# A change to a kernel

A Trainium2 kernel in raw Bass. Each change is traced through the code before it is run; then its result is given, and at the end why.

## The inputs

The reference program's inputs, by name, type and shape:

~~~text
x: float32 [4, 512, 128]
ctx_1024: float32 [4, 77, 128]
L0_attn_Wq: float32 [128, 128]
L0_attn_Wk: float32 [128, 128]
L0_attn_Wv: float32 [128, 128]
L0_attn_Wo: float32 [128, 128]
L0_xattn_Wq: float32 [128, 128]
L0_xattn_bq: float32 [128]
L0_xattn_Wk: float32 [128, 128]
L0_xattn_bk: float32 [128]
L0_xattn_Wv: float32 [128, 128]
L0_xattn_bv: float32 [128]
L0_xattn_Wo: float32 [128, 128]
L0_xattn_bo: float32 [128]
L0_ffn_gate_w: float32 [8, 128]
L0_ffn_w1: float32 [8, 128, 256]
L0_ffn_w2: float32 [8, 256, 128]
L0_ffn_w3: float32 [8, 128, 256]
L1_attn_Wq: float32 [128, 128]
L1_attn_Wk: float32 [128, 128]
L1_attn_Wv: float32 [128, 128]
L1_attn_Wo: float32 [128, 128]
L1_attn_bo: float32 [128]
L1_attn_proj: float32 [16, 32, 8]
L1_xattn_ln_gamma: float32 [128]
L1_xattn_ln_beta: float32 [128]
L1_xattn_w_q: float32 [128, 1024]
L1_xattn_w_kv: float32 [128, 2048]
L1_xattn_w_out: float32 [1024, 128]
L1_xattn_b_out: float32 [128]
L1_xattn_gate: float32 [1]
L1_ffn_scores: float32 [512, 8]
L1_ffn_expert_weights: float32 [512, 2]
L1_ffn_expert_indices: int32 [512, 2]
L1_ffn_w1: float32 [8, 128, 512]
L1_ffn_w2: float32 [8, 512, 128]
L1_ffn_bias: float32 [128]
L2_attn_Wq: float32 [1024, 128]
L2_attn_Wk: float32 [1024, 128]
L2_attn_Wv: float32 [1024, 128]
L2_attn_pre_proj: float32 [16, 16]
L2_attn_post_proj: float32 [16, 16]
L2_attn_mem_k: float32 [16, 64, 64]
L2_attn_mem_v: float32 [16, 64, 64]
L2_attn_Wout: float32 [128, 1024]
L2_attn_bout: float32 [128]
L2_xattn_w_q: float32 [128, 128]
L2_xattn_b_q: float32 [128]
L2_xattn_w_k: float32 [128, 128]
L2_xattn_b_k: float32 [128]
L2_xattn_w_v: float32 [128, 128]
L2_xattn_b_v: float32 [128]
L2_xattn_w_o: float32 [128, 128]
L2_xattn_b_o: float32 [128]
L2_ffn_wr: float32 [128, 8]
L2_ffn_br: float32 [8]
L2_ffn_w1: float32 [8, 128, 512]
L2_ffn_b1: float32 [8, 512]
L2_ffn_w2: float32 [8, 512, 128]
L2_ffn_b2: float32 [8, 128]
L3_attn_Wq: float32 [128, 128]
L3_attn_bq: float32 [128]
L3_attn_Wk: float32 [128, 128]
L3_attn_bk: float32 [128]
L3_attn_Wv: float32 [128, 128]
L3_attn_bv: float32 [128]
L3_attn_Wo: float32 [128, 128]
L3_attn_bo: float32 [128]
L3_attn_prior_lambda: float32 []
L3_xattn_Wq: float32 [128, 128]
L3_xattn_Wk: float32 [128, 128]
L3_xattn_Wv: float32 [128, 128]
L3_xattn_Wo: float32 [128, 128]
L3_xattn_bo: float32 [128]
L3_ffn_router_w: float32 [8, 128]
L3_ffn_experts_bias: float32 [8]
L3_ffn_w1: float32 [8, 128, 256]
L3_ffn_w3: float32 [8, 128, 256]
L3_ffn_w2: float32 [8, 256, 128]
L3_ffn_sw1: float32 [1, 128, 256]
L3_ffn_sw3: float32 [1, 128, 256]
L3_ffn_sw2: float32 [1, 256, 128]
~~~

## The kernel

This version passes the check below. Parts that the changes do not touch are left out, as marked.

~~~python
from contextlib import ExitStack
import numpy as np
import concourse.bass as bass
from concourse import mybir
F32 = mybir.dt.float32
I32 = mybir.dt.int32
ALU = mybir.AluOpType
ACT = mybir.ActivationFunctionType
AX = mybir.AxisListType.X
P = 128
D = 128
B = 4
S = 512
NT = S // P
NH = 16
SC = 77
E = 8
BANK = 512
# ... lines 19 to 21 left out
def columns(*pieces):
    at, out = 0, {}
# ... lines 24 to 31 left out
FAVOR, NFAVOR = columns(("wq", D), ("wk", D), ("wv", D), ("wo", D), ("proj", 32), ("blk", D * 4), ("blkh", NH * 4))
ATT64, NATT64 = columns(("wq", 1024), ("wk", 1024), ("wv", 1024), ("wo", 1024), ("bq", 8), ("bk", 8),
                        ("gamma", D), ("beta", D), ("gate", 1))
TALK, NTALK = columns(("wq", 1024), ("wk", 1024), ("wv", 1024), ("wo", 1024), ("memk", 512), ("memv", 1024),
# ... lines 36 to 43 left out
ROWS, NROWS = columns(("zero", D), ("x0_bv", D), ("x0_bo", D), ("a1_bo", D), ("x1_bo", D), ("f1_b", D), ("a2_bo", D),
# ... lines 45 to 47 left out
class Core:
    def row(self, name, at=0, n=None):
        c, w = ROWS[name]
        return self.rows[0:1, c + at:c + at + (w if n is None else n)]
    def const(self, name):
        c, w = CONST[name]
        return self.consts[:, c:c + w]
class Chain:
    def __init__(self, engine, sem):
        self.engine, self.sem, self.n = engine, sem, 0
    def done(self, ins):
        ins.then_inc(self.sem, 1)
        self.n += 1
    def wait(self):
        self.engine.wait_ge(self.sem, self.n)
class Step:
    def __init__(self, core, ctx, index, pieces):
        self.core, self.nc, self.ctx, self.index = core, core.nc, ctx, index
        self.pieces = pieces
# ... lines 67 to 69 left out
    def piece(self, name):
        c, w = self.pieces[name]
        return self.w[:, c:c + w]
    def sb(self, name, shape, dt=F32):
        return self.ctx.enter_context(self.nc.sbuf_tensor(f"{name}_{self.index}", shape, dt))
    def ps(self, name, shape):
        return self.ctx.enter_context(self.nc.psum_tensor(f"{name}_{self.index}", shape, F32))
    def sem(self, name):
        s = self.ctx.enter_context(self.nc.semaphore(f"{name}_{self.index}", num=FIRST_SEM + len(self.sems)))
        self.sems.append(s)
        return s
    def end_pass(self):
        nums = sorted(s.num for s in self.sems)
        assert nums == list(range(nums[0], nums[-1] + 1)), nums
        self.nc.all_engine_barrier(sems_to_clear=range(nums[0], nums[-1] + 1))
def begin(core, index, step):
    nc = core.nc
    with nc.Block() as block:
        @block.sync
        def _(sp):
            k = core.order.index(index)
            if k + 1 < len(core.order):
                nxt = core.order[k + 1]
                sp.dma_start(core.arena[nxt % 2][:, 0:WIDTHS[nxt]], core.packed[nxt]).then_inc(core.arrived[nxt % 2], 16)
            sp.wait_ge(core.arrived[index % 2], 16 * (k // 2 + 1))
class Norm:
    def __init__(self, st, affine=False):
        self.st, self.affine = st, affine
        self.xnT = st.sb("xnT", [P, S])
# ... lines 99 to 101 left out
        self.turned = st.sem("ln_turned")
# ... lines 103 to 105 left out
        core = self.st.core
# ... lines 107 to 114 left out
    def normalise(self, dve, chain, src):
        core = self.st.core
        dve.wait_ge(self.rstd_ready, self.round)
        for t in range(NT):
            chain.done(dve.tensor_scalar(core.xn[:, t, :], src[:, t, :], core.ln_mv[:, t, 0:1], core.ln_rstd[:, t:t + 1],
                                         ALU.subtract, ALU.mult))
# ... lines 121 to 136 left out
        core = self.st.core
# ... lines 138 to 149 left out
def normalise_first(core, name):
    with ExitStack() as ctx:
        st = Step(core, ctx, name, {})
        norm = Norm(st)
        done = st.sem("dve_done")
        with core.nc.Block() as block:
            @block.vector
            def _(dve):
                chain = Chain(dve, done)
                norm.statistics(dve, chain, core.X[:, 0])
                norm.normalise(dve, chain, core.X[:, 0])
            @block.gpsimd
            def _(pool):
                norm.gpsimd(pool)
        st.end_pass()
def self_attention(core, index, pieces, rows, rope):
    nc = core.nc
    dh = 8
    scale = float(dh) ** -0.5
    NU = NH * NT
    width = [P * (t + 1) if rope else S for t in range(NT)]
    TURN, KEEP, WEIGH = 4, 4, 8
    NSC, NPR, NPT = 3, 6, 6
    with ExitStack() as ctx:
        st = Step(core, ctx, index, pieces)
        norm = Norm(st)
        QT, KT, VT = st.sb("QT", [P, S]), st.sb("KT", [P, S]), st.sb("VT", [P, S])
        KM = st.sb("KM", [P, NH, S])
# ... lines 178 to 181 left out
        sc = st.sb("sc", [P, NSC, S])
        pr = st.sb("pr", [P, NPR, S])
        PTs = st.sb("PTs", [P, NPT, S])
        low = st.sb("low", [P, NU])
        den, rden = st.sb("den", [P, NH, NT]), st.sb("rden", [P, NH, NT])
        O, OT = st.sb("O", [P, NT, D]), st.sb("OT", [P, S])
        ps_s = st.ps("ps_s", [P, 3, BANK])
        ps_t = st.ps("ps_t", [P, 3, BANK])
        ps_o = st.ps("ps_o", [P, BANK])
# ... lines 191 to 194 left out
        scored, shifted = st.sem("scored"), st.sem("shifted")
        exped, turned, kept_a, kept_v, weighted = (st.sem(n) for n in ("exped", "turned", "kept_a", "kept_v", "weighted"))
        o_ready, o_turned, oT_ready, out_made, v_turned, v_ready = (st.sem(n) for n in (
            "o_ready", "o_turned", "oT_ready", "out_made", "v_turned", "v_ready"))
        ident = core.const("ident")
# ... lines 200 to 202 left out
        else:
            addend_v = addend
            with nc.Block() as block:
                @block.vector
                def _(dve):
                    gauss = st.piece("gauss").rearrange("p (t s) -> p t s", t=NT)
                    for t in range(NT):
                        dve.tensor_scalar(addend[:, t, :], gauss[:, t, :], st.piece("lam"), -1.0, ALU.mult, ALU.mult)
        def kept(engine, u):
            engine.wait_ge(kept_v if u % 2 else kept_a, u // 2 + 1)
        with nc.Fori(0, B) as b:
            with nc.Block() as block:
                @block.gpsimd
                def _(pool):
                    norm.gpsimd(pool)
                @block.tensor
                def _(pe):
# ... lines 220 to 231 left out
                    for step in range(NU + WEIGH):
# ... lines 233 to 242 left out
                        if 0 <= u < NU:
                            t = u % NT
                            pe.wait_ge(exped, u + 1)
# ... lines 246 to 249 left out
                            ins.then_inc(turned, 1)
                        u = step - WEIGH
                        if u >= 0:
# ... lines 253 to 260 left out
                            ins.then_inc(weighted, 1)
                    for t in range(NT):
                        pe.wait_ge(o_ready, t + 1)
                        ins = pe.transpose(ps_m[:, t * P:(t + 1) * P], O[:, t, :], ident)
                    ins.then_inc(o_turned, 1)
                    pe.wait_ge(oT_ready, 1)
# ... lines 267 to 269 left out
                    ins.then_inc(out_made, 1)
                @block.scalar
                def _(act):
                    norm.scalar(act, ps_m)
                    dest = (raw[:, 0, :], raw[:, 1, :]) if rope else (QT[:], KT[:])
                    for n, i in enumerate((1, 0)):
                        act.wait_ge(qkv_made, n + 1)
                        act.activation(dest[i], ps_s[:, i, :], ACT.Identity, bias=st.piece(("bq", "bk")[i])).then_inc(qkv_kept, 1)
                    act.wait_ge(qkv_made, 3)
                    act.activation(VT[:], ps_s[:, 2, :], ACT.Identity, bias=st.piece("bv")).then_inc(qkv_kept, 1)
                    for step in range(NU + KEEP):
                        u = step
                        if u < NU:
                            h, t = divmod(u, NT)
                            act.wait_ge(shifted, u + 1)
                            if u >= NPR:
                                act.wait_ge(turned, u - NPR + 1)
                            act.activation(pr[:, u % NPR, 0:width[t]], sc[:, u % NSC, 0:width[t]], ACT.Exp,
                                           bias=low[:, u:u + 1], scale=-1.0, accum_out=den[:, h, t:t + 1]).then_inc(exped, 1)
                        u = step - KEEP
                        if u >= 0 and u % 2 == 0:
                            act.wait_ge(turned, u + 1)
                            if u >= NPT:
                                act.wait_ge(weighted, u - NPT + 1)
                            n = width[u % NT]
                            act.activation(PTs[:, u % NPT, 0:n], ps_t[:, u % 3, 0:n], ACT.Copy).then_inc(kept_a, 1)
                    act.wait_ge(o_turned, 1)
                    act.activation(OT[:], ps_m[:], ACT.Copy).then_inc(oT_ready, 1)
                @block.vector
                def _(dve):
                    chain = Chain(dve, dve_done)
                    if rope:
                        for n, i in enumerate((1, 0)):
                            dve.wait_ge(qkv_kept, n + 1)
                            chain.done(dve.tensor_tensor((QT, KT)[i][:], raw[:, i, :], st.piece("cos"), ALU.mult))
                            dve.wait_ge(swapped, n + 1)
                            chain.done(dve.tensor_tensor(rot[:, i, :], ps_t[:, i, :], st.piece("sin"), ALU.mult))
                        chain.wait()
                        chain.done(dve.tensor_tensor(KT[:], KT[:], rot[:, 1, :], ALU.add))
                        dve.tensor_tensor(QT[:], QT[:], rot[:, 0, :], ALU.add).then_inc(keys_ready, 1)
                        chain.wait()
                    else:
                        dve.wait_ge(qkv_kept, 2)
                    def mask_keys(h):
                        dve.tensor_scalar(KM[:, h, :], KT[:], core.const("head8")[:, h:h + 1], -scale, ALU.mult,
                                          ALU.mult).then_inc(keys_ready, 1)
                    mask_keys(0)
                    mask_keys(1)
                    dve.wait_ge(v_turned, 1)
                    dve.tensor_copy(Vt[:].rearrange("p t d -> p (t d)"), ps_m[:]).then_inc(v_ready, 1)
                    for step in range(NU + KEEP):
                        u = step
                        if u < NU:
                            h, t = divmod(u, NT)
                            if t == 0 and h + 2 < NH:
                                mask_keys(h + 2)
                            dve.wait_ge(scored, u + 1)
                            if u >= NSC:
                                dve.wait_ge(exped, u - NSC + 1)
                            dve.tensor_tensor_reduce(sc[:, u % NSC, 0:width[t]], ps_s[:, u % 3, 0:width[t]],
                                                     addend_v[:, t, 0:width[t]], 1.0, BIG, ALU.add, ALU.min,
                                                     low[:, u:u + 1]).then_inc(shifted, 1)
                        u = step - KEEP
                        if u >= 0 and u % 2 == 1:
                            dve.wait_ge(turned, u + 1)
                            if u >= NPT:
                                dve.wait_ge(weighted, u - NPT + 1)
                            n = width[u % NT]
                            dve.tensor_copy(PTs[:, u % NPT, 0:n], ps_t[:, u % 3, 0:n]).then_inc(kept_v, 1)
                        if step == NU - 8:
                            norm.next_statistics(dve, chain, b)
                        if step == NU - 4:
                            norm.next_normalise(dve, chain, b)
                    dve.wait_ge(exped, NU)
                    chain.done(dve.reciprocal(rden[:].rearrange("p h t -> p (h t)"), den[:].rearrange("p h t -> p (h t)")))
                    chain.wait()
                    dve.wait_ge(weighted, NU)
                    ov = O[:].rearrange("p t (h d) -> p t h d", h=NH)
                    pv = ps_o[:].rearrange("p (t h d) -> p t h d", t=NT, h=NH)
                    for t in range(NT):
                        dve.tensor_tensor(ov[:, t], pv[:, t], rden[:, :, t].unsqueeze(2).to_broadcast([P, NH, dh]),
                                          ALU.mult).then_inc(o_ready, 1)
                    dve.wait_ge(out_made, 1)
                    x = core.X[:, b].rearrange("p t d -> p (t d)")
                    dve.tensor_tensor(x, ps_s[:, 0, :], x, ALU.add)
            st.end_pass()
def cross_attention(core, index, pieces, rows, dh):
    nc = core.nc
# ... lines 358 to 399 stand in the diff
                def _(pool):
# ... lines 401 to 562 stand in the diff
    gated = "w3" in pieces
    NE = pieces["w1"][1] // (256 if gated else 512)
    H = pieces["w1"][1] // NE
    NK = H // P
    given = routing == "given"
    passes = 1 if given else B
    picks = {"softmax2": 2, "top2softmax": 2, "argmax": 1, "given": 0}[routing]
    with ExitStack() as ctx:
        st = Step(core, ctx, index, pieces)
        norm = Norm(st)
        hT = st.sb("hT", [P, 2, NK, S])
        act_h = st.sb("act_h", [P, 2, S])
        logit = st.sb("logit", [P, NT, 15])
        top = st.sb("top", [P, NT, 8])
        hit = st.sb("hit", [P, NT, 15])
        e_x = st.sb("e_x", [P, NT, E])
        small = st.sb("small", [P, 3, NT])
        cw = st.sb("cw", [P, NT, NE])
        idx = st.sb("idx", [P, NT, 2])
        cw2 = st.sb("cw2", [P, NT, E])
        ps_r = st.ps("ps_r", [P, BANK])
        ps_a = st.ps("ps_a", [P, 2, BANK])
        ps_g = st.ps("ps_g", [P, 2, BANK])
        ps_y = st.ps("ps_y", [P, 2, BANK])
        dve_done = st.sem("dve_done")
        routed, lx_ready, ex_ready, up_made, act_made, hid_ready, down_made, added = (st.sem(n) for n in (
            "routed", "lx_ready", "ex_ready", "up_made", "act_made", "hid_ready", "down_made", "added"))
        begin(core, index, st)
        def w_up(name, e, k):
            c, _ = pieces[name]
            return st.w[:, c + (e * NK + k) * P:c + (e * NK + k + 1) * P]
        with nc.Fori(0, passes) as b:
            with nc.Block() as block:
                @block.gpsimd
                def _(pool):
                    norm.gpsimd(pool, 0 if given else 1)
                @block.tensor
                def _(pe):
                    norm.tensor(pe, ps_r)
                    pe.wait_ge(norm.xnT_ready, 1)
                    if not given:
                        c, _ = pieces["router"]
                        for t in range(NT):
                            bias = {"argmax": "f2_br", "top2softmax": "f3_br"}.get(routing)
                            ins = pe.matmul(ps_r[:, t * E:(t + 1) * E], norm.xnT[:, t * P:(t + 1) * P], st.w[:, c:c + E],
                                            start=True, stop=bias is None)
                            if bias:
                                ins = pe.matmul(ps_r[:, t * E:(t + 1) * E], core.ones[:, :], core.row(bias), start=False, stop=True)
                        ins.then_inc(routed, 1)
                    def up(e, k):
# ... lines 613 to 615 left out
                        ins = pe.matmul(ps_a[:, i % 2, :], w_up("w1", e, k), norm.xnT[:], start=True, stop=True)
                        if gated:
                            ins = pe.matmul(ps_g[:, i % 2, :], w_up("w3", e, k), norm.xnT[:], start=True, stop=True)
                        ins.then_inc(up_made, 1)
                    def down(e):
                        pe.wait_ge(hid_ready, (e + 1) * NK)
                        if e >= 2:
                            pe.wait_ge(added, NT * (e - 1))
# ... lines 624 to 638 left out
                def _(act):
                    norm.scalar(act, ps_r)
                    if routing in ("softmax2", "top2softmax"):
                        act.wait_ge(lx_ready, 1)
                        act.activation(e_x[:], e_x[:], ACT.Exp).then_inc(ex_ready, 1)
                    for e in range(NE):
                        for k in range(NK):
                            i = e * NK + k
                            act.wait_ge(up_made, i + 1)
                            if gated:
                                if i >= 2:
                                    act.wait_ge(hid_ready, i - 1)
                                act.activation(act_h[:, i % 2, :], ps_a[:, i % 2, :], ACT.Silu).then_inc(act_made, 1)
                            else:
                                if e >= 2:
                                    act.wait_ge(down_made, e - 1)
                                bias = st.piece("b1")[:, i:i + 1] if "b1" in pieces else 0.0
                                act.activation(hT[:, e % 2, k, :], ps_a[:, i % 2, :], ACT.Gelu, bias=bias).then_inc(hid_ready, 1)
                @block.vector
                def _(dve):
# ... lines 659 to 661 left out
                    if given:
                        wt = st.piece("weights").rearrange("p (t k) -> p t k", t=NT)
                        chain.done(dve.tensor_copy(idx[:], core.indices[:]))
                        chain.wait()
# ... lines 666 to 668 left out
                        chain.wait()
                        chain.done(dve.tensor_tensor(cw[:], cw[:], cw2[:], ALU.add))
                        chain.wait()
# ... lines 672 to 742 left out
        if given:
            with nc.Block() as block:
                @block.tensor
                def _(pe):
                    pe.matmul(ps_r[:, 0:D], core.ones[:, :], core.row("f1_b"), start=True, stop=True).then_inc(routed, 1)
                @block.vector
                def _(dve):
                    dve.wait_ge(routed, 1)
                    x = core.X[:].rearrange("p b t d -> p (b t) d")
                    dve.tensor_tensor(x, ps_r[:, 0:D].unsqueeze(1).to_broadcast([P, B * NT, D]), x, ALU.add)
# ... lines 753 to 755 left out
def favor_attention(core, index):
    nc = core.nc
    pieces = FAVOR
    dh, M = 8, 32
# ... lines 760 to 762 left out
    with ExitStack() as ctx:
        st = Step(core, ctx, index, pieces)
        norm = Norm(st)
# ... lines 766 to 772 left out
        mx, cc = st.sb("mx", [P, 2, NT, NH]), st.sb("cc", [P, 2, NT, NH])
        phT = st.sb("phT", [P, 2, NF, P])
        KV = st.sb("KV", [P, NF, D + NH])
        rden = st.sb("rden", [P, NT, NH])
        O, OT = st.sb("O", [P, NT, D]), st.sb("OT", [P, S])
# ... lines 778 to 780 left out
        ps_t = st.ps("ps_t", [P, BANK])
        ps_o = st.ps("ps_o", [P, 2, BANK])
# ... lines 783 to 785 left out
        shifted, exped, phi_ready, kv_made, kv_kept, kv_ready = (st.sem(n) for n in (
            "shifted", "exped", "phi_ready", "kv_made", "kv_kept", "kv_ready"))
        q_turned, qT_ready, weighted, o_ready, o_turned, oT_ready, out_made = (st.sem(n) for n in (
            "q_turned", "qT_ready", "weighted", "o_ready", "o_turned", "oT_ready", "out_made"))
        ident = core.const("ident")
        begin(core, index, st)
        with nc.Block() as block:
            @block.vector
            def _(dve):
                for h in range(NH):
                    dve.tensor_scalar(proj[:, h, :], st.piece("proj"), core.const("head8")[:, h:h + 1], None, ALU.mult)
                for t in range(NT):
                    dve.memset(V1[:, t, D:D + 1], 1.0)
        with nc.Fori(0, B) as b:
            with nc.Block() as block:
                @block.gpsimd
                def _(pool):
                    norm.gpsimd(pool)
                @block.tensor
                def _(pe):
# ... lines 806 to 859 left out
                def _(act):
                    norm.scalar(act, ps_t)
                    scale = float(dh) ** -0.5
# ... lines 863 to 883 left out
                def _(dve):
                    chain = Chain(dve, dve_done)
                    dve.wait_ge(n_made, 1)
                    def shift(u):
                        i, t = divmod(u, NT)
                        dve.wait_ge(f_made, u + 1)
                        f = ps_f[:, u % 2, :].rearrange("p (h m) -> p h m", h=NH)
                        chain.done(dve.tensor_reduce(mx[:, i, t, :], f, AX, ALU.max))
                        chain.wait()
                        chain.done(dve.scalar_tensor_tensor(cc[:, i, t, :], ps_n[:, u * NH:(u + 1) * NH], 0.5, mx[:, i, t, :],
                                                            ALU.mult, ALU.add))
                        chain.wait()
                        if u >= 2:
                            dve.wait_ge(exped, u - 1)
                        dve.tensor_tensor(sh[:, u % 2, :].rearrange("p (h m) -> p h m", h=NH), f,
                                          cc[:, i, t, :].unsqueeze(2).to_broadcast([P, NH, M]), ALU.subtract).then_inc(shifted, 1)
# ... lines 900 to 930 left out
def talking_attention(core, index):
    nc = core.nc
    pieces = TALK
    dh, NM, TOP = 64, 64, 64
    NJ = NH * dh // P
    Q = 64
    R = 8
# ... lines 938 to 940 left out
    scale = float(dh) ** -0.5
    ROUNDS = TOP // 8
    STEPS = 1 + ROUNDS + ROUNDS - 1 + 1
    NDT = 5
# ... lines 945 to 954 left out
    with ExitStack() as ctx:
        st = Step(core, ctx, index, pieces)
        norm = Norm(st)
        QB = st.sb("QB", [P, 2, NJ, 2, Q])
        KT = st.sb("KT", [P, NJ, S])
        spare = core.arena[(index + 1) % 2][:, NATT8:ARENA]
        V = spare[:, 0:NT * NJ * P].rearrange("p (t n) -> p t n", t=NT)
        W = spare[:, NT * NJ * P:NT * NJ * P + 2 * (NM + S)].rearrange("p (a n) -> p a n", a=2)
        S1 = spare[:, NT * NJ * P + 2 * (NM + S):NT * NJ * P + 4 * (NM + S)].rearrange("p (a n) -> p a n", a=2)
        at = NT * NJ * P + 4 * (NM + S)
        post = spare[:, at:at + 4 * P].rearrange("p (a n) -> p a n", a=4)
        OT = spare[:, at + 4 * P:at + 4 * P + NJ * Q].rearrange("p (j s) -> p j s", j=NJ)
# ... lines 967 to 970 left out
        top = st.sb("top", [P, 4, ROUNDS, 8])
        nb = st.sb("nb", [P, 4])
        den, rden = st.sb("den", [P, 2]), st.sb("rden", [P, 4])
        AT = st.sb("AT", [P, NC, NH, Q])
        ps_t = st.ps("ps_t", [P, 2, BANK])
        ps_m = st.ps("ps_m", [P, 2, BANK])
        ps_c = st.ps("ps_c", [P, 2, BANK])
        ps_o = st.ps("ps_o", [P, BANK])
        ps_x = st.ps("ps_x", [P, BANK])
        dve_done = st.sem("dve_done")
        made, kept, qk_made, st_kept, turned, s_kept, mixed, m_kept = (st.sem(n) for n in (
            "made", "kept", "qk_made", "st_kept", "turned", "s_kept", "mixed", "m_kept"))
        step = (st.sem("step_even"), st.sem("step_odd"))
        nb_ready, exped, chosen, cleared, post_ready, back, at_kept = (st.sem(n) for n in (
            "nb_ready", "exped", "chosen", "cleared", "post_ready", "back", "at_kept"))
        weighted, oT_ready, out_made, added, q_made, q_kept = (st.sem(n) for n in (
            "weighted", "oT_ready", "out_made", "added", "q_made", "q_kept"))
        ident = core.const("ident")
# ... lines 989 to 995 left out
            def _(dve):
                dve.memset(QB[:], 0.0)
# ... lines 998 to 1078 left out
                    def turn(g):
                        q, k = divmod(g, NG)
                        cs = chunks(q)
                        pe.wait_ge(st_kept, st_before(q + 1))
                        if g >= 1:
                            pe.wait_ge(s_kept, 2 * g)
                        for c in cs:
                            r = rows_of(q, c)
                            out = ps_t[:, 1, 0:NM] if c == NT else ps_t[:, 0, c * P:c * P + r]
                            ins = pe.transpose(out, ST[0:r, q % 2, c, k].rearrange("p h r -> p (h r)"), ident[0:r, 0:r])
                        ins.then_inc(turned, 1)
# ... lines 1090 to 1300 left out
    core = Core()
    core.nc = nc
    core.order = list(SUBLAYERS)
    core.packed = {i: ins[f"w{i}"] for i in core.order}
    with ExitStack() as ctx:
        def sb(name, shape, dt=F32):
            return ctx.enter_context(nc.sbuf_tensor(name, shape, dt))
        core.X = sb("X", [P, B, NT, D])
        core.ln_stats, core.ln_mv = sb("ln_stats", [P, NT, 6]), sb("ln_mv", [P, NT, 2])
        core.ln_var, core.ln_rstd = sb("ln_var", [P, NT]), sb("ln_rstd", [P, NT])
        core.xn = sb("xn", [P, NT, D])
        core.consts = sb("consts", [P, NCONST])
        core.rows = sb("rows", [1, NROWS])
        core.ones = sb("ones", [1, P])
        core.ctxT = sb("ctxT", [P, B, SC])
        core.indices = sb("indices", [P, NT, 2], I32)
        core.arena = [sb("arena_even", [P, ARENA]), sb("arena_odd", [P, ARENA])]
        core.arrived = [ctx.enter_context(nc.semaphore("arrived_even")), ctx.enter_context(nc.semaphore("arrived_odd"))]
# ... lines 1319 to 1322 left out
            def _(sp):
                first = core.order[0]
                sp.dma_start(core.X[:].rearrange("p b t d -> p (b t d)"), ins["x"]).then_inc(loaded, 16)
                sp.dma_start(core.consts[:], ins["consts"]).then_inc(loaded, 16)
                sp.dma_start(core.arena[first % 2][:, 0:WIDTHS[first]], core.packed[first]).then_inc(core.arrived[first % 2], 16)
                sp.dma_start(core.rows[:], ins["rows"]).then_inc(loaded, 16)
                sp.dma_start(core.ctxT[:].rearrange("p b s -> p (b s)"), ins["ctxT"]).then_inc(loaded, 16)
                sp.dma_start(core.indices[:].rearrange("p t k -> p (t k)"), ins["indices"]).then_inc(loaded, 16)
                sp.wait_ge(loaded, 5 * 16)
            @block.vector
            def _(dve):
                dve.memset(core.ones[:], 1.0)
# ... lines 1335 to 1339 left out
            def _(sp):
                sp.dma_start(out, core.X[:].rearrange("p b t d -> p (b t d)")).then_inc(stored, 16)
                sp.wait_ge(stored, 16)
# ... lines 1343 to 1390 left out
    for period, weight, sigma in ((1.0, 0.8, 0.5), (30.0, 0.4, 2.0)):
# ... lines 1392 to 1399 left out
    def att(prefix, names, bq=None, bk=None, bv=None):
# ... lines 1401 to 1416 left out
    ins = {
        "w0": _pack(SELF_ROPE, {**att("L0_attn_", cap), **rope}),
        "w1": _pack(ATT8, att("L0_xattn_", cap, "bq", "bk")),
        "w2": _pack(FF0, {"w1": up(a["L0_ffn_w1"]), "w3": up(a["L0_ffn_w3"]), "w2": down(a["L0_ffn_w2"]),
                          "router": a["L0_ffn_gate_w"].T}),
        "w3": _pack(FAVOR, {**att("L1_attn_", cap), "proj": a["L1_attn_proj"].transpose(0, 2, 1).reshape(P, 32),
# ... lines 1423 to 1429 left out
                           "wo": tiles(a["L2_attn_Wout"].T),
# ... lines 1431 to 1442 left out
    rows = np.zeros((1, NROWS), np.float32)
# ... lines 1444 to 1458 left out
    ins = {k: nc.dram_tensor(f"{k}_dram", v.shape, mybir.dt.from_np(v.dtype), kind="ExternalInput").ap()
           for k, v in used.items()}
# ... lines 1461 to 1464 left out
~~~

## The check

Each version is built for the chip and then run in the instruction-level simulator with its race detector on. The run must end, and the outputs must be finite and agree with the reference within bounds. A version can fail by a data race, a semaphore race, a deadlock, NaN or inf, wrong values, a read of memory that it has not written, or a refusal by the build. The simulator fills memory that was never written with NaN and refuses most reads of bytes that still belong to an earlier tile.

## Change 1, to the kernel above

~~~diff
--- before.py
+++ after.py
@@ -358,42 +358,96 @@
     NJ = NH * dh // P
     scale = float(dh) ** -0.5
     wide = dh == 64
-    G = 4
+    G, HU = 4, NH // 2
+    NU = 2 * NT
+    NB = 2 if wide else 3
+    n_v = min(BANK, NJ * P)
+    NV = NJ * P // n_v
     head_mask = "head64" if wide else "head8"
+    def turns_o(u):
+        return wide or u % 2 == 1
+    program = []
+    for r in range(NU + 4):
+        for kind, u in (("scores", r), ("out", r - 4), ("turn", r - 1), ("turn_o", r - 3), ("weigh", r - 2)):
+            if 0 <= u < NU and (kind != "out" or u % 2 == 1) and (kind != "turn_o" or turns_o(u)):
+                program.append((kind, u))
+    uses = [(kind, u, g) for kind, u in program if kind in ("out", "turn", "turn_o") for g in range(2 if kind == "turn" else 1)]
+    use_no = {use: n for n, use in enumerate(uses)}
     with ExitStack() as ctx:
         st = Step(core, ctx, index, pieces)
         norm = Norm(st, affine=wide)
-        cT = st.sb("cT", [P, SC])
         QT = st.sb("QT", [P, NJ, S])
-        KM = st.sb("KM", [P, NH, SC])
-        V = st.sb("V", [SC, NJ * P])
-        sc = st.sb("sc", [P, 2, NH, SC])
-        pr = st.sb("pr", [P, 2, NH, SC])
-        PTs = st.sb("PTs", [SC, 2, NH, P])
-        mx, den, rden = st.sb("mx", [P, NT, NH]), st.sb("den", [P, NT, NH]), st.sb("rden", [P, NT, NH])
-        O, OT = st.sb("O", [P, 2, NJ * P]), st.sb("OT", [P, 2, NJ, P])
+        KM = st.sb("KM", [P, B, NH, SC])
+        V = st.sb("V", [SC, B, NJ * P])
+        sc = st.sb("sc", [P, 2, HU, SC])
+        pr = st.sb("pr", [P, 3, HU, SC])
+        PTs = st.sb("PTs", [SC, 3, HU, P])
+        mx, den, rden = (st.sb(n, [P, NU, HU]) for n in ("mx", "den", "rden"))
+        O, OT = st.sb("O", [P, 4, HU * dh]), st.sb("OT", [P, 2, NJ, P])
         gate = st.sb("gate", [P, 1])
         ps_s = st.ps("ps_s", [P, 4, BANK])
-        ps_t = st.ps("ps_t", [P, 2, BANK])
-        ps_o = st.ps("ps_o", [P, 2, BANK])
+        ps_t = st.ps("ps_t", [P, NB, BANK])
+        ps_o = st.ps("ps_o", [P, 2 if wide else 1, BANK])
         dve_done = st.sem("dve_done")
-        ctx_ready, q_made, q_kept, k_made, k_kept, v_made, v_kept = (st.sem(n) for n in (
-            "ctx_ready", "q_made", "q_kept", "k_made", "k_kept", "v_made", "v_kept"))
-        scored, shifted, exped, summed, turned, kept = (st.sem(n) for n in (
-            "scored", "shifted", "exped", "summed", "turned", "kept"))
+        k_made, k_kept, v_made, v_kept = (st.sem(n) for n in ("k_made", "k_kept", "v_made", "v_kept"))
+        q_made, q_kept_a, q_kept_v = (st.sem(n) for n in ("q_made", "q_kept_a", "q_kept_v"))
+        scored, shifted, exped, summed, turned, kept_a, kept_v = (st.sem(n) for n in (
+            "scored", "shifted", "exped", "summed", "turned", "kept_a", "kept_v"))
         weighted, o_ready, o_turned, oT_ready, out_made, added = (st.sem(n) for n in (
             "weighted", "o_ready", "o_turned", "oT_ready", "out_made", "added"))
         ident = core.const("ident")
         begin(core, index, st)
-        if wide:
-            with nc.Block() as block:
-                @block.scalar
-                def _(act):
-                    act.activation(gate[:], st.piece("gate"), ACT.Tanh)
         def weight(name, j):
             c, _ = pieces[name]
             return st.w[:, c + j * P:c + (j + 1) * P]
-        NO = max(1, NJ // 4)
+        with nc.Block() as block:
+            @block.tensor
+            def _(pe):
+                for j in range(NJ):
+                    if j >= NB:
+                        pe.wait_ge(k_kept, (j - NB + 1) * (NH // NJ))
+                    pe.matmul(ps_t[:, j % NB, 0:B * SC], weight("wk", j), core.ctxT[:].rearrange("p b s -> p (b s)"),
+                              start=True, stop=True).then_inc(k_made, 1)
+                c, _ = pieces["wv"]
+                for i in range(B * NV):
+                    b, j = divmod(i, NV)
+                    if i >= 4:
+                        pe.wait_ge(v_kept, i - 3)
+                    pe.matmul(ps_s[0:SC, i % 4, 0:n_v], core.ctxT[:, b], st.w[:, c + j * n_v:c + (j + 1) * n_v], start=True, stop=False)
+                    pe.matmul(ps_s[0:SC, i % 4, 0:n_v], core.ones[:, 0:SC], core.row(rows["bv"], j * n_v, n_v),
+                              start=False, stop=True).then_inc(v_made, 1)
+            @block.scalar
+            def _(act):
+                if wide:
+                    act.activation(gate[:], st.piece("gate"), ACT.Tanh)
+                for i in range(B * NV):
+                    b, j = divmod(i, NV)
+                    act.wait_ge(v_made, i + 1)
+                    act.activation(V[:, b, j * n_v:(j + 1) * n_v], ps_s[0:SC, i % 4, 0:n_v], ACT.Copy).then_inc(v_kept, 1)
+            @block.vector
+            def _(dve):
+                for j in range(NJ):
+                    dve.wait_ge(k_made, j + 1)
+                    for h in range(j * (NH // NJ), (j + 1) * (NH // NJ)):
+                        dve.tensor_scalar(KM[:, :, h, :], ps_t[:, j % NB, 0:B * SC].rearrange("p (b s) -> p b s", b=B),
+                                          st.piece("bk")[:, j:j + 1], core.const(head_mask)[:, h:h + 1],
+                                          ALU.add, ALU.mult).then_inc(k_kept, 1)
+        st.end_pass()
+        def freed(engine, n):
+            kind, u, g = uses[n]
+            if kind == "turn":
+                engine.wait_ge((kept_a, kept_v)[g], u + 1)
+            elif kind == "turn_o":
+                engine.wait_ge(oT_ready, turns_before(u) + 1)
+            else:
+                engine.wait_ge(added, u // 2 + 1)
+        def turns_before(u):
+            return u if wide else u // 2
+        def bank_s(u):
+            return ps_s[:, 2 * (u % 2):2 * (u % 2) + 2, 0:G * SC].rearrange("p g (h s) -> p g h s", h=G)
+        def outputs(u):
+            return ps_o[:, u % 2, :] if wide else ps_o[:, 0, (u % 4) * HU * dh:(u % 4 + 1) * HU * dh]
+        n_o = 2 if wide else 4
         with nc.Fori(0, B) as b:
             with nc.Block() as block:
                 @block.gpsimd
@@ -401,162 +455,150 @@
                     norm.gpsimd(pool, 2 if wide else 1)
                 @block.tensor
                 def _(pe):
-                    pe.wait_ge(ctx_ready, 1)
-                    for j in range(NJ):
-                        if j >= 2:
-                            pe.wait_ge(k_kept, (j - 1) * (NH // NJ))
-                        pe.matmul(ps_o[:, j % 2, 0:SC], weight("wk", j), cT[:], start=True, stop=True).then_inc(k_made, 1)
-                    n = min(BANK, NJ * P)
-                    c, _ = pieces["wv"]
-                    for j in range(NJ * P // n):
-                        pe.matmul(ps_s[0:SC, j, 0:n], cT[:], st.w[:, c + j * n:c + (j + 1) * n], start=True, stop=False)
-                        pe.matmul(ps_s[0:SC, j, 0:n], core.ones[:, 0:SC], core.row(rows["bv"], j * n, n),
-                                  start=False, stop=True).then_inc(v_made, 1)
                     norm.tensor(pe, ps_t[:, 0, :])
                     pe.wait_ge(norm.xnT_ready, 1)
                     for j in range(NJ):
-                        if j >= 2:
-                            pe.wait_ge(q_kept, j - 1)
-                        pe.matmul(ps_s[:, 2 + j % 2, :], weight("wq", j), norm.xnT[:], start=True, stop=True).then_inc(q_made, 1)
-                    pe.wait_ge(k_kept, NH)
-                    pe.wait_ge(v_kept, NJ * P // n)
-                    pe.wait_ge(q_kept, NJ)
-                    def scores(t):
-                        if t >= 1:
-                            pe.wait_ge(shifted, t)
-                        for g in range(NH // G):
+                        if j >= 4:
+                            pe.wait_ge((q_kept_a, q_kept_v)[j % 2], (j - 4) // 2 + 1)
+                        pe.matmul(ps_s[:, j % 4, :], weight("wq", j), norm.xnT[:], start=True, stop=True).then_inc(q_made, 1)
+                    pe.wait_ge(q_kept_a, (NJ + 1) // 2)
+                    if wide:
+                        pe.wait_ge(q_kept_v, NJ // 2)
+                    def bank(kind, u, g=0):
+                        n = use_no[kind, u, g]
+                        if n >= NB:
+                            freed(pe, n - NB)
+                        return n % NB
+                    for kind, u in program:
+                        t, half = divmod(u, 2)
+                        if kind == "scores":
+                            if u >= 2:
+                                pe.wait_ge(shifted, u - 1)
+                            for g in range(2):
+                                h0 = half * HU + g * G
+                                at = 2 * (u % 2) + g
+                                if wide:
+                                    for h in range(h0, h0 + G):
+                                        ins = pe.matmul(ps_s[:, at, (h % G) * SC:(h % G + 1) * SC], QT[:, h // 2, t * P:(t + 1) * P],
+                                                        KM[:, b, h, :], start=True, stop=True)
+                                else:
+                                    ins = pe.matmul(ps_s[:, at, 0:G * SC], QT[:, 0, t * P:(t + 1) * P],
+                                                    KM[:, b, h0:h0 + G, :].rearrange("p h s -> p (h s)"), start=True, stop=True)
+                            ins.then_inc(scored, 1)
+                        elif kind == "turn":
+                            pe.wait_ge(exped, u + 1)
+                            for g in range(2):
+                                at = bank("turn", u, g)
+                                for h in range(G):
+                                    ins = pe.transpose(ps_t[0:SC, at, h * P:(h + 1) * P], pr[:, u % 3, g * G + h, :], ident)
+                                ins.then_inc(turned, 1)
+                        elif kind == "weigh":
+                            pe.wait_ge(kept_a, u + 1)
+                            pe.wait_ge(kept_v, u + 1)
+                            if u >= n_o:
+                                pe.wait_ge(o_ready, u - n_o + 1)
+                            for h in range(HU):
+                                at = (half * HU + h) * dh
+                                ins = pe.matmul(outputs(u)[:, h * dh:(h + 1) * dh], PTs[:, u % 3, h, :],
+                                                V[:, b, at:at + dh], start=True, stop=True)
+                            ins.then_inc(weighted, 1)
+                        elif kind == "turn_o":
+                            pe.wait_ge(o_ready, u + 1)
+                            at = bank("turn_o", u)
                             if wide:
-                                for h in range(g * G, (g + 1) * G):
-                                    ins = pe.matmul(ps_s[:, g, (h % G) * SC:(h % G + 1) * SC], QT[:, h // 2, t * P:(t + 1) * P],
-                                                    KM[:, h, :], start=True, stop=True)
+                                for j in range(4):
+                                    ins = pe.transpose(ps_t[:, at, j * P:(j + 1) * P], O[:, u % 4, j * P:(j + 1) * P], ident)
                             else:
-                                ins = pe.matmul(ps_s[:, g, 0:G * SC], QT[:, 0, t * P:(t + 1) * P],
-                                                KM[:, g * G:(g + 1) * G, :].rearrange("p h s -> p (h s)"), start=True, stop=True)
-                        ins.then_inc(scored, 1)
-                    def turn(t):
-                        pe.wait_ge(exped, t + 1)
-                        for g in range(NH // G):
-                            i = t * 4 + g
-                            if i >= 2:
-                                pe.wait_ge(kept, i - 1)
-                            for h in range(g * G, (g + 1) * G):
-                                ins = pe.transpose(ps_t[0:SC, i % 2, (h % G) * P:(h % G + 1) * P], pr[:, t % 2, h, :], ident)
-                            ins.then_inc(turned, 1)
-                    def weigh(t):
-                        pe.wait_ge(kept, 4 * (t + 1))
-                        if t >= 1:
-                            pe.wait_ge(o_ready, t)
-                        for h in range(NH):
-                            at = h * dh
-                            ins = pe.matmul(ps_o[:, at // BANK, at % BANK:at % BANK + dh], PTs[:, t % 2, h, :],
-                                            V[:, at:at + dh], start=True, stop=True)
-                        ins.then_inc(weighted, 1)
-                    def project(t):
-                        pe.wait_ge(o_ready, t + 1)
-                        if t >= 1:
-                            pe.wait_ge(added, t)
-                        pe.wait_ge(kept, min(4 * (t + 2), 4 * NT))
-                        for g in range(NO):
-                            for j in range(g * 4, min((g + 1) * 4, NJ)):
-                                ins = pe.transpose(ps_t[:, g, (j % 4) * P:(j % 4 + 1) * P], O[:, t % 2, j * P:(j + 1) * P], ident)
-                        ins.then_inc(o_turned, 1)
-                        pe.wait_ge(oT_ready, t + 1)
-                        for j in range(NJ):
-                            pe.matmul(ps_t[:, 0, 0:D], OT[:, t % 2, j, :], weight("wo", j), start=(j == 0), stop=False)
-                        pe.matmul(ps_t[:, 0, 0:D], core.ones[:, :], core.row(rows["bo"]), start=False, stop=True).then_inc(out_made, 1)
-                    scores(0)
-                    for t in range(NT + 1):
-                        if t < NT:
-                            if t >= 2:
-                                pe.wait_ge(added, t - 1)
-                            turn(t)
-                            if t + 1 < NT:
-                                scores(t + 1)
-                            weigh(t)
-                        if t >= 1:
-                            if t < NT:
-                                pe.wait_ge(kept, 4 * (t + 1))
-                            project(t - 1)
+                                both = O[:, u % 4 - 1:u % 4 + 1, :].rearrange("p u n -> p (u n)")
+                                ins = pe.transpose(ps_t[:, at, 0:P], both, ident)
+                            ins.then_inc(o_turned, 1)
+                        else:
+                            at = bank("out", u)
+                            pe.wait_ge(oT_ready, turns_before(u) + 1)
+                            for j in range(NJ):
+                                pe.matmul(ps_t[:, at, 0:D], OT[:, t % 2, j, :], weight("wo", j), start=(j == 0), stop=False)
+                            pe.matmul(ps_t[:, at, 0:D], core.ones[:, :], core.row(rows["bo"]), start=False, stop=True).then_inc(out_made, 1)
                 @block.scalar
                 def _(act):
-                    act.activation(cT[:], core.ctxT[:, b], ACT.Copy).then_inc(ctx_ready, 1)
-                    n = min(BANK, NJ * P)
-                    for j in range(NJ * P // n):
-                        act.wait_ge(v_made, j + 1)
-                        act.activation(V[:, j * n:(j + 1) * n], ps_s[0:SC, j, 0:n], ACT.Copy).then_inc(v_kept, 1)
                     norm.scalar(act, ps_t[:, 0, :])
-                    for j in range(NJ):
+                    for j in range(0, NJ, 2):
                         act.wait_ge(q_made, j + 1)
-                        act.activation(QT[:, j, :], ps_s[:, 2 + j % 2, :], ACT.Identity, bias=st.piece("bq")[:, j:j + 1]).then_inc(q_kept, 1)
-                    for t in range(NT + 1):
-                        if t < NT:
-                            act.wait_ge(shifted, t + 1)
-                            if t >= 2:
-                                act.wait_ge(turned, 4 * (t - 1))
-                                act.wait_ge(summed, t - 1)
-                            act.activation(pr[:, t % 2], sc[:, t % 2], ACT.Exp, scale=scale).then_inc(exped, 1)
-                            for g in range(NH // G):
-                                act.wait_ge(turned, 4 * t + g + 1)
-                                if t >= 2:
-                                    act.wait_ge(weighted, t - 1)
-                                act.activation(PTs[:, t % 2, g * G:(g + 1) * G, :].rearrange("p h s -> p (h s)"),
-                                               ps_t[0:SC, (4 * t + g) % 2, :], ACT.Copy).then_inc(kept, 1)
-                        if t >= 1:
-                            act.wait_ge(o_turned, t)
-                            for g in range(NO):
-                                m = min(4, NJ)
-                                ins = act.activation(OT[:, (t - 1) % 2, g * 4:g * 4 + m, :].rearrange("p j s -> p (j s)"),
-                                                     ps_t[:, g, 0:m * P], ACT.Copy)
-                            ins.then_inc(oT_ready, 1)
+                        act.activation(QT[:, j, :], ps_s[:, j % 4, :], ACT.Identity, bias=st.piece("bq")[:, j:j + 1]).then_inc(q_kept_a, 1)
+                    for r in range(NU + 4):
+                        u = r - 1
+                        if 0 <= u < NU:
+                            act.wait_ge(turned, 2 * u + 1)
+                            if u >= 3:
+                                act.wait_ge(weighted, u - 2)
+                            act.activation(PTs[:, u % 3, 0:G, :].rearrange("p h s -> p (h s)"),
+                                           ps_t[0:SC, use_no["turn", u, 0] % NB, :], ACT.Copy).then_inc(kept_a, 1)
+                        u = r
+                        if u < NU:
+                            act.wait_ge(shifted, u + 1)
+                            if u >= 3:
+                                act.wait_ge(turned, 2 * (u - 2))
+                                act.wait_ge(summed, u - 2)
+                            act.activation(pr[:, u % 3], sc[:, u % 2], ACT.Exp, scale=scale).then_inc(exped, 1)
+                        u = r - 3
+                        if 0 <= u < NU and turns_o(u):
+                            act.wait_ge(o_turned, turns_before(u) + 1)
+                            if u // 2 >= 2:
+                                act.wait_ge(out_made, u // 2 - 1)
+                            m = 4 if wide else 1
+                            j = (u % 2) * 4 if wide else 0
+                            act.activation(OT[:, (u // 2) % 2, j:j + m, :].rearrange("p j s -> p (j s)"),
+                                           ps_t[:, use_no["turn_o", u, 0] % NB, 0:m * P], ACT.Copy).then_inc(oT_ready, 1)
                 @block.vector
                 def _(dve):
                     chain = Chain(dve, dve_done)
-                    for j in range(NJ):
-                        dve.wait_ge(k_made, j + 1)
-                        for h in range(j * (NH // NJ), (j + 1) * (NH // NJ)):
-                            dve.tensor_scalar(KM[:, h, :], ps_o[:, j % 2, 0:SC], st.piece("bk")[:, j:j + 1],
-                                              core.const(head_mask)[:, h:h + 1], ALU.add, ALU.mult).then_inc(k_kept, 1)
                     if wide:
                         norm.second(dve, chain)
-                    def shift(t):
-                        dve.wait_ge(scored, t + 1)
-                        v = ps_s[:, :, 0:G * SC].rearrange("p g (h s) -> p g h s", h=G)
-                        chain.done(dve.tensor_reduce(mx[:, t, :].rearrange("p (g h) -> p g h", g=NH // G), v, AX, ALU.max))
-                        chain.wait()
-                        if t >= 2:
-                            dve.wait_ge(exped, t - 1)
-                        top = mx[:, t, :].rearrange("p (g h) -> p g h", g=NH // G).unsqueeze(3).to_broadcast([P, NH // G, G, SC])
-                        dve.tensor_tensor(sc[:, t % 2].rearrange("p (g h) s -> p g h s", g=NH // G), v, top,
-                                          ALU.subtract).then_inc(shifted, 1)
-                    def normalise(t):
-                        dve.wait_ge(exped, t + 1)
-                        dve.tensor_reduce(den[:, t, :], pr[:, t % 2], AX, ALU.add).then_inc(summed, 1)
-                        dve.wait_ge(summed, t + 1)
-                        chain.done(dve.reciprocal(rden[:, t, :], den[:, t, :]))
-                        chain.wait()
-                        dve.wait_ge(weighted, t + 1)
-                        if t >= 2:
-                            dve.wait_ge(o_turned, t - 1)
-                        src = ps_o[:].rearrange("p c n -> p (c n)")[:, 0:NJ * P].rearrange("p (h d) -> p h d", h=NH)
-                        dve.tensor_tensor(O[:, t % 2].rearrange("p (h d) -> p h d", h=NH), src,
-                                          rden[:, t, :].unsqueeze(2).to_broadcast([P, NH, dh]), ALU.mult).then_inc(o_ready, 1)
-                    shift(0)
-                    for t in range(NT + 1):
-                        if t + 1 < NT:
-                            shift(t + 1)
-                        if t < NT:
-                            normalise(t)
-                        if t == 1:
+                    for j in range(1, NJ, 2):
+                        dve.wait_ge(q_made, j + 1)
+                        dve.tensor_scalar(QT[:, j, :], ps_s[:, j % 4, :], st.piece("bq")[:, j:j + 1], None, ALU.add).then_inc(q_kept_v, 1)
+                    for r in range(NU + 4):
+                        u = r
+                        if u < NU:
+                            dve.wait_ge(scored, u + 1)
+                            top = mx[:, u, :].rearrange("p (g h) -> p g h", g=2)
+                            chain.done(dve.tensor_reduce(top, bank_s(u), AX, ALU.max))
+                            chain.wait()
+                            if u >= 2:
+                                dve.wait_ge(exped, u - 1)
+                            dve.tensor_tensor(sc[:, u % 2].rearrange("p (g h) s -> p g h s", g=2), bank_s(u),
+                                              top.unsqueeze(3).to_broadcast([P, 2, G, SC]), ALU.subtract).then_inc(shifted, 1)
+                        u = r - 1
+                        if 0 <= u < NU:
+                            dve.wait_ge(turned, 2 * u + 2)
+                            if u >= 3:
+                                dve.wait_ge(weighted, u - 2)
+                            dve.tensor_copy(PTs[:, u % 3, G:HU, :].rearrange("p h s -> p (h s)"),
+                                            ps_t[0:SC, use_no["turn", u, 1] % NB, :]).then_inc(kept_v, 1)
+                            dve.tensor_reduce(den[:, u, :], pr[:, u % 3], AX, ALU.add).then_inc(summed, 1)
+                        u = r - 4
+                        if 0 <= u < NU and u % 2 == 1:
+                            x = core.X[:, b, u // 2, :]
+                            at = use_no["out", u, 0] % NB
+                            dve.wait_ge(out_made, u // 2 + 1)
+                            if wide:
+                                dve.scalar_tensor_tensor(x, ps_t[:, at, 0:D], gate[:], x, ALU.mult, ALU.add).then_inc(added, 1)
+                            else:
+                                dve.tensor_tensor(x, ps_t[:, at, 0:D], x, ALU.add).then_inc(added, 1)
+                        u = r - 2
+                        if 0 <= u < NU:
+                            dve.wait_ge(summed, u + 1)
+                            chain.done(dve.reciprocal(rden[:, u, :], den[:, u, :]))
+                            chain.wait()
+                            dve.wait_ge(weighted, u + 1)
+                            if u >= 4:
+                                dve.wait_ge(o_turned, u - 3 if wide else (u - 4) // 2 + 1)
+                            dve.tensor_tensor(O[:, u % 4, :].rearrange("p (h d) -> p h d", h=HU),
+                                              outputs(u).rearrange("p (h d) -> p h d", h=HU),
+                                              rden[:, u, :].unsqueeze(2).to_broadcast([P, HU, dh]), ALU.mult).then_inc(o_ready, 1)
+                        if r == 3:
                             norm.next_statistics(dve, chain, b)
-                        if t == 2:
+                        if r == 5:
                             norm.next_normalise(dve, chain, b)
-                        if t >= 1:
-                            x = core.X[:, b, t - 1, :]
-                            dve.wait_ge(out_made, t)
-                            if wide:
-                                dve.scalar_tensor_tensor(x, ps_t[:, 0, 0:D], gate[:], x, ALU.mult, ALU.add).then_inc(added, 1)
-                            else:
-                                dve.tensor_tensor(x, ps_t[:, 0, 0:D], x, ALU.add).then_inc(added, 1)
             st.end_pass()
 def feed_forward(core, index, pieces, routing):
     nc = core.nc
~~~

### Trace

**Step 1, the diff in order.**
- Constants: `HU = 8`, `NU = 8` units of half the heads, `NB` = 2 if wide else 3, `n_v`, `NV`. New tables `program`, `uses` and `use_no` hand out the banks of `ps_t`.
- Buffers: `cT` goes. `KM` and `V` gain a B axis. `sc`, `pr`, `PTs`, `mx`, `den`, `rden`, `O` and `OT` are resized to half-head units with 2, 3 or 4 slots.
- PSUM: `ps_s` 4 banks, `ps_t` NB, `ps_o` 2 or 1.
- Semaphores: `ctx_ready`, `q_kept` and `kept` go. `q_kept_a`, `q_kept_v`, `kept_a` and `kept_v` come.
- A preamble block makes K and V for all B, followed by `st.end_pass()`.
- Helpers `freed`, `turns_before`, `bank_s`, `outputs` are added.
- The tensor, scalar and vector bodies in the Fori become round-based.

**Step 2, capacity and shapes.** PSUM: wide 4+2+2 = 8 banks, narrow 4+3+1 = 8 banks. Both fit. The K matmul writes B*SC = 308 columns, V writes 512 or 128, and scores write 4*77 = 308 per bank. All are at most 512. SBUF for the wide step: the listed large buffers go from about 78 KB to about 93 KB per partition. `ARENA` is left out, so the total cannot be formed.

**Step 3, the preamble.** Wide: j=0,1 use banks 0,1. At j=2 PE waits `k_kept` >= (2-2+1)*2 = 2, which DVE gives after both heads of j=0. At j=7 it waits 12, after j=5. For V, i=4 waits `v_kept` >= 1 and i=7 waits 4; `ps_s` slot i%4 has then been read. `KM` and `V` are written here for every b before the loop. DVE reads `ps_t`, ACT reads `ps_s`, so their banks are disjoint. `ps_t` is read as `p b s` with b outer, which matches `core.ctxT` flattened. The `end_pass` barrier separates this block from the loop and clears the semaphores. Closed.

**Step 4, Q projection.** Wide: j=4 waits `q_kept_a` >= 1, j=5 waits `q_kept_v` >= 1, j=7 waits `q_kept_v` >= 2. Before scores, PE waits 4 and 4. Narrow: `q_kept_a` >= 1 and no vector wait, and `range(1, 1, 2)` is empty. These counts agree.

**Step 5, the `ps_t` table for wide.** The program order inside a round is scores(r), out(r-4) if odd, turn(r-1), turn_o(r-3), weigh(r-2). The use numbers come out as:
- r=1: turn0 = 0,1
- r=2: turn1 = 2,3
- r=3: turn2 = 4,5; turn_o0 = 6
- r=4: turn3 = 7,8; turn_o1 = 9
- r=5: out1 = 10; turn4 = 11,12; turn_o2 = 13
- r=6: turn5 = 14,15; turn_o3 = 16
- r=7: out3 = 17; turn6 = 18,19

With NB = 2, use n waits for the release of use n-2.

**Step 6, wide rounds 1 to 4.** Does everything move?
- r=2: uses 2,3 wait `kept_a` >= 1 and `kept_v` >= 1, given by ACT and DVE in their round 1.
- r=3: uses 4,5 wait `kept_a`, `kept_v` >= 2 (round 2). Use 6 waits `kept_a` >= 3 (ACT round 3, which needs `turned` >= 5; use 4 gives it).
- turn_o0 waits `o_ready` >= 1, which DVE gives in round 2 after `weighted` >= 1.
- r=4: use 7 waits `kept_v` >= 3 (DVE round 3, `turned` >= 6). Use 8 waits `oT_ready` >= 1, from ACT round 3 after `o_turned` >= 1.
- Use 9 waits `kept_a` >= 4, ACT round 4, `turned` >= 7 and `weighted` >= 1. turn_o1 waits `o_ready` >= 2, DVE round 3 with `weighted` >= 2, which was issued in PE round 3.

All are met.

**Step 7, wide round 5.** PE: scores5 waits `shifted` >= 4, met. out1 is use 10 and waits on use 8 = turn3 g1, `kept_v` >= 4, given by DVE round 4 after `turned` >= 8. It then waits `oT_ready` >= turns_before(1)+1 = 2, given by ACT round 4. `out_made` becomes 1. turn4 g0, use 11, waits on use 9 (turn_o1), `oT_ready` >= 2, met, and `turned` becomes 9.

turn4 g1, use 12, waits on use 10, which is out1: `engine.wait_ge(added, u // 2 + 1)`, so `added` >= 1.

Who gives `added` = 1? Only DVE, in the branch `u = r - 4` at r=5 (u=1). In that same round DVE first executes the branch `u = r - 1`, with u=4: `dve.wait_ge(turned, 2 * u + 2)`, so `turned` >= 10. `turned` = 10 comes only from turn4 g1. PE waits for `added` >= 1 before issuing it, and DVE waits for `turned` >= 10 before the addition.

**Step 8, can anything break the cycle?** ACT raises neither `added` nor `turned`. Its round 5 passes `turned` >= 9, then stops at `o_turned` >= 3, when it needs later work from PE. The `end_pass` clear means no old value of `added` is present. Each engine follows its written order, so no schedule avoids the cycle. It needs only `wide`, that is dh == 64, for which `ATT64` with its `gate` piece exists. The sublayer list is left out, but the pieces show that the wide form is meant to be used.

**Step 9, the narrow table, NB = 3.** Uses: turn0..turn2 = 0..5; r=4: turn3 = 6,7, turn_o1 = 8; r=5: out1 = 9, turn4 = 10,11; r=6: turn5 = 12,13, turn_o3 = 14; r=7: out3 = 15, turn6 = 16,17; r=8: turn7 = 18,19. Use 11 waits on 8: `oT_ready` >= 1, ACT round 4. Use 12 waits on 9: `added` >= 1, DVE round 5, a round earlier. Use 18 waits on 15, `added` >= 2, DVE round 7. There is no cycle here, so the narrow step ends.

**Step 10, narrow `ps_o`.** All four quarters share one bank. weigh1 waits for `kept_a` and `kept_v` >= 2. DVE gives `kept_v` = 2 in round 2 before it reads `outputs(0)` for `o_ready` = 1. weigh(u) waits on `o_ready` only from u=4. So PE may write columns 128..255 while DVE reads 0..127 of the same bank. The Trainium skill's PSUM page says that a TensorE write and a VectorE read of one bank and quadrant at once raise a collision even at disjoint columns. The bytes never overlap, though, and whether the two coincide depends on timing. This is a possible conflict, in the earlier and narrower sublayer.

**Step 11, the other rings.** `pr` slot u%3: ACT waits `turned` >= 2(u-2) and `summed` >= u-2, so unit u-3 is finished. `PTs` waits `weighted` >= u-2. `O` slot u%4 at u=4 waits `o_turned` >= 1 both ways. `OT` waits `out_made` >= u//2-1. `sc` waits `exped` >= u-1. `bank_s` is released by `shifted` >= u-1. These close.

**Step 12, weighing.** The cycle of step 7 is certain in the wide form on every schedule. The shared bank of step 10 is a conflict that depends on timing, and it would be met earlier if the checker works by bank. The certain fault ranks first. The forecast is a hang at round 5 of the wide cross attention, with PE on `added` >= 1 and DVE on `turned` >= 10.

Verdict before the run: it deadlocks (chance of passing: 3 in 100).

### Result

The version failed with a data race.

~~~text
PsumBankConflict: PSUM bank conflict (core 0): DVE READ(ps_o_1) and the earlier PE WRITE(ps_o_1) both use PSUM bank 7, partitions 0-31, and nothing orders them: the earlier instruction is PE instruction #1695 and engine DVE is only synchronized with PE instructions through #1680.
Prior Instruction I-1825 :  PE Matmult out=[dt.float32@ps_o_1_set+96:[[512, 128], [1, 8]]] in=[dt.float32@V_1_set:R[PE_tmp_1823][[512, 77], [1, 8]], dt.float32@PTs_1_set+1536:[[3072, 77], [1, 128]]] start_tensor_calc=True stop_tensor_calc=True tile_size=(128, 128) tile_position=(0, 0) 
Current Instruction I-2094 : DVE TensorTensor wait:S[weighted_1]>=1 out=[dt.float32@O_1_set:[[256, 128], [1, 64]]] in=[dt.float32@ps_o_1_set:[[512, 128], [1, 64]], dt.float32@rden_1_set:[[64, 128], [1, 8], [0, 8]]] op=AluOpType.mult  update:S[o_ready_1]++1
~~~

## Trying a fix

Step 10 found this: with `ps_o` one narrow bank, PE instruction #1695, weighing unit 1, writes bank 7 while I-2094 reads unit 0; DVE knows PE only through #1680. `n_o` must be 1 there. The edit also mends the wide cycle of step 7, still hidden.

~~~diff
--- before.py
+++ after.py
@@ -448,5 +448,5 @@
         def outputs(u):
             return ps_o[:, u % 2, :] if wide else ps_o[:, 0, (u % 4) * HU * dh:(u % 4 + 1) * HU * dh]
-        n_o = 2 if wide else 4
+        n_o = 2 if wide else 1
         with nc.Fori(0, B) as b:
             with nc.Block() as block:
@@ -568,12 +568,4 @@
                             dve.tensor_tensor(sc[:, u % 2].rearrange("p (g h) s -> p g h s", g=2), bank_s(u),
                                               top.unsqueeze(3).to_broadcast([P, 2, G, SC]), ALU.subtract).then_inc(shifted, 1)
-                        u = r - 1
-                        if 0 <= u < NU:
-                            dve.wait_ge(turned, 2 * u + 2)
-                            if u >= 3:
-                                dve.wait_ge(weighted, u - 2)
-                            dve.tensor_copy(PTs[:, u % 3, G:HU, :].rearrange("p h s -> p (h s)"),
-                                            ps_t[0:SC, use_no["turn", u, 1] % NB, :]).then_inc(kept_v, 1)
-                            dve.tensor_reduce(den[:, u, :], pr[:, u % 3], AX, ALU.add).then_inc(summed, 1)
                         u = r - 4
                         if 0 <= u < NU and u % 2 == 1:
@@ -585,4 +577,12 @@
                             else:
                                 dve.tensor_tensor(x, ps_t[:, at, 0:D], x, ALU.add).then_inc(added, 1)
+                        u = r - 1
+                        if 0 <= u < NU:
+                            dve.wait_ge(turned, 2 * u + 2)
+                            if u >= 3:
+                                dve.wait_ge(weighted, u - 2)
+                            dve.tensor_copy(PTs[:, u % 3, G:HU, :].rearrange("p h s -> p (h s)"),
+                                            ps_t[0:SC, use_no["turn", u, 1] % NB, :]).then_inc(kept_v, 1)
+                            dve.tensor_reduce(den[:, u, :], pr[:, u % 3], AX, ALU.add).then_inc(summed, 1)
                         u = r - 2
                         if 0 <= u < NU:
~~~

Narrow weighing of unit u now waits for `o_ready` >= u, which DVE gives one round earlier, so the bank is never shared. In wide rounds 5 and 7, DVE adds after `out_made`, before it waits for the later turn, so use 12 and use 19 get `added`. Counts recounted to round 11 close for both forms. No space changes. The left-out `Norm` lines and later sublayers remain the main risk. Chance of passing: 86 in 100.

The patched version passed the check.

The run confirms an ordered narrow `ps_o` and, if the left-out sublayer list calls it, a wide form that ends; it was not on a chip, and no run tested either hunk alone or showed the cycle. "`n_o` must be 1 there" is too strong: a second `ps_o` bank, taken from `ps_t`, would also do. The patch cures the fault. It gives up the overlap of weighing unit u with dividing unit u - 1; the form with a second `ps_o` bank would keep it.

## Why change 1 failed

The deciding rule is in the Trainium skill's PSUM page: access is guarded by bank and quadrant, not by address. Disjoint columns of one bank, on the same quadrant, therefore still need an order between PE and DVE. On a chip, if the two overlap in time, the page gives `PSUM_COLLISION`, status 1004 and mostly wrong read data (not run). The old kernel was protected by `pe.wait_ge(o_ready, t)` before each later `weigh`.

The trace in hindsight. Step 12 went wrong: "The certain fault ranks first." Step 10 had already found the missing order between weigh1 and the read of `outputs(0)`, but called it a matter of timing. The check asks whether two accesses are ordered, so the missing wait was enough, and "w1" packed as `ATT8` puts the narrow form in an early sublayer, as step 10 itself said.

Step 10 also gave wrong columns. `HU * dh` is 8 * 8 = 64, so DVE reads 0 to 63 and unit 1 occupies 64 to 127, not 128 to 255. Step 1 misread some buffers: `mx`, `den` and `rden` have `NU` = 8 slots, not 2, 3 or 4, and `OT` keeps its old shape `[P, 2, NJ, P]`. Neither slip bears on the result.

The cycle of steps 7 and 8 holds on recount: turn4 g1 waits `added` >= 1, while DVE waits `turned` >= 10 before adding. No run shows it. The patched version lacks it, since DVE performs the addition before that `turned` wait.

To carry over. When a change packs ring slots of a PSUM tile into one bank, check that accesses by different engines to any of its slots on the same quadrant are ordered, reads and writes alike, and, when forecasting which fault the run reports, rank an unordered pair in an early sublayer above a deadlock in a later one.
